# A change to a kernel

A Trainium2 kernel in raw Bass. Each change is traced through the code before it is run; then its result is given, and at the end why.

## The inputs

From the reference program:

~~~python
kernel_name = 'mk_xattn_ffn_d2_seqx_r8_b511b6'
~~~

The reference program's inputs, by name, type and shape:

~~~text
x: float32 [4, 256, 128]
ctx_1024: float32 [4, 512, 128]
mask_BxSxS2_bf1: bool [4, 256, 512]
mask_Bx1xSxS2_ik1: int32 [4, 1, 256, 512]
L0_xattn_Wq: float32 [128, 128]
L0_xattn_Wkv: float32 [128, 256]
L0_xattn_Wo: float32 [128, 128]
L0_ffn_W_r: float32 [128, 128]
L0_ffn_W_k: float32 [128, 128]
L0_ffn_W_v: float32 [128, 128]
L0_ffn_mu_r: float32 [128]
L0_ffn_mu_k: float32 [128]
L1_xattn_wQ_w: float32 [128, 128]
L1_xattn_wQ_b: float32 [128]
L1_xattn_wK_w: float32 [128, 128]
L1_xattn_wK_b: float32 [128]
L1_xattn_wV_w: float32 [128, 128]
L1_xattn_wV_b: float32 [128]
L1_xattn_wO_w: float32 [128, 128]
L1_xattn_wO_b: float32 [128]
L1_ffn_router_w: float32 [8, 128]
L1_ffn_gate_w: float32 [8, 352, 128]
L1_ffn_up_w: float32 [8, 352, 128]
L1_ffn_down_w: float32 [8, 128, 352]
~~~

## The kernel

This version passes the check below. Parts that the changes do not touch are left out, as marked.

~~~python
import concourse.bass as bass
from concourse import mybir
from contextlib import ExitStack
F32 = mybir.dt.float32
BF16 = mybir.dt.bfloat16
I32 = mybir.dt.int32
U32 = mybir.dt.uint32
ALU = mybir.AluOpType
ACT = mybir.ActivationFunctionType
AX_X = mybir.AxisListType.X
P = 128
B, SQ, SK, D = 4, 256, 512, 128
QT, KT = SQ // P, SK // P
TILES = B * QT
TOK = B * SQ
H0, D0 = 2, 64
H1, D1 = 16, 8
SPLIT = 3
ROWS = SPLIT * SPLIT * D1
GH = 4
GROUPS = H1 // GH
UNITS = B * GROUPS
MROWS = 2 * GH
R = MROWS + ROWS
E, I = 8, 352
ITILES = [(0, 128), (128, 128), (256, 96)]
HALF = P // 2
PHASE_BATCHES = (range(B // 2), range(B // 2, B))
PHASE_TOK = tuple(SQ * len(bs) for bs in PHASE_BATCHES)
PHASE_STEPS = tuple((E + (n - E) // HALF + 1) // 2 for n in PHASE_TOK)
PHASE_AT = (0, PHASE_STEPS[0])
STEPS = sum(PHASE_STEPS)
BIN_HALVES = tuple(n // HALF for n in PHASE_TOK)
BINS_ROWS = tuple(HALF * (E * n + 2 * k - n) for n, k in zip(BIN_HALVES, PHASE_STEPS))
EXPERT = 2 * I + 3 * D
STAGES = 7
STAGES_SOONER = 3
BIG = float(2 ** 32)
EPS = 1e-5
VW = D1 + 1
ROW = 2 * D + 1
NO_TOKEN = 1 << 20
YBUFS = 8
W_SIZES = [("Wq0", 128), ("Wk0", 128), ("Wv0", 128), ("Wo0", 256), ("Wr", 128), ("Wk", 128), ("Wv", 128),
           ("wQ", 128), ("wK", 128), ("wV", 128), ("wO", 128), ("router", E), ("mu_r", 1), ("mu_k", 1),
           ("bQ", 1), ("bK", 1), ("bV", 128), ("bO", 128)]
W_FIRST = 3 * 128
C_SIZES = [("ident", 128), ("tri", 128), ("rank8", QT * E), ("floor8", QT * E), ("thresholds", E * BIN_HALVES[0]), ("upto", 64), ("bins", QT * E),
           ("ids", TILES), ("row0", PHASE_STEPS[0]), ("slot_tile", 2 * PHASE_STEPS[0] * E)]
C_FIRST = 128
def columns(sizes):
    at, out = 0, {}
    for name, n in sizes:
        out[name] = (at, at + n)
        at += n
    return out, at
WCOL, WTOT = columns(W_SIZES)
CCOL, CTOT = columns(C_SIZES)
N0 = B * H0 * QT
SLOTS = N0 + 2
PLACE = {name: "A" for name in ("lnT", "q", "PV", "l2T", "rr", "vv", "l3T", "wO", "nT", "lg")}
PLACE |= {name: "M" for name in ("k0_", "wo", "kk", "fm", "oT", "pos", "Q")}
PLACE |= {name: "T" for name in ("v0_", "K", "V")}
MOVED = {}
AHEAD = 2
EARLY_AT = {"Q": 13, "parts": 13, "n0": -7, "q": -5, "k0_": -5, "PV": 5, "kk": 9, "wo": 6, "s2": 6, "n2": 7, "fm": 8, "n3": 12, "l2T": 8}
LATE_AT = {"k2": 9, "V": 4, "l3T": 12, "s0": -8, "rr": 9, "lnT": -6, "v0_": 2, "vv": 11, "s3": 11, "K": 3}
def beside0(offsets, extra):
    out = {u: list(extra.get(u, ())) for u in range(SLOTS)}
    for name, at in offsets.items():
        for b in range(AHEAD if at < 0 else 0, B):
            if 0 <= 4 * b + at < SLOTS:
                out[4 * b + at].append((name, b))
    return out
# ... lines 75 to 77 left out
FIRST_Q = {15: (0, 4), 16: (4, 8), 17: (8, 12)}
LEAD = 6
BINS_FILLED_AT = {(2, 0): 0, (8, 0): 1}
# ... lines 81 to 94 left out
ROWS_TURNED_AT, GATES_AT = (15, 0), (15, 1)
LAST_TURN = (0, 0)
BESIDE2 = {(0, 1): [("oT", 3)], (0, 3): [("wO", 3), ("s4", 3)], (1, 0): [("n4", 3)], (1, 3): [("nT", 3)], (2, 0): [("lg", 3), ("hot", 3)],
           (2, 3): [("pos", 3)], (3, 0): [("tabA", 1)], (3, 3): [("tabB", 1)]}
ROWS_IN_BESIDE = {(13, 2): 0, (13, 3): 1, (14, 1): 2, (14, 2): 3, (14, 3): 4, (15, 0): 5, (15, 2): 6, (15, 3): 7}
ROWS_IN_AT = {3: (8,), 4: (9,), 5: (10, 11), 6: (12,), 7: (13,), 8: (14,), 9: (15,)}
def experts_parts():
    return [(s, part) for s in range(-2, STEPS + 1) for part in range(4)]
def biased(u, j):
    return j == 2 or j == 3 and u < UNITS - 1
def phase_of(b):
    return b // len(PHASE_BATCHES[0])
def scores_at(u):
    return (u + 4, u + 5) if u % 2 == 0 and u + 4 < N0 else ()
# ... lines 109 to 134 left out
def placed(jobs):
    used, out = {}, {}
    for name, at in jobs:
        out[name] = (at, used.get(at, 0))
        used[at] = used.get(at, 0) + 1
    return out, used
JOBS, JOBS_AT = placed(jobs_in_order())
def norms_in_order():
    out = [("s0", 0), ("s0", 1)]
    for u in range(SLOTS):
        out += [n for n in EARLY0[u] + LATE0[u] if n[0] in ("s0", "s2", "s3")]
    for w in range(UNITS):
        for j in range(GH):
            out += [n for n in BESIDE1.get((w, j), []) if n[0] in ("s2", "s3", "s4")]
    return out + [n for at in experts_parts() for n in BESIDE2.get(at, []) if n[0] == "s4"]
NORM = {name: k + 1 for k, name in enumerate(norms_in_order())}
SCALED_BY_POOL = {("n3", 2), ("n2", 3), ("n3", 3), ("n4", 0), ("n4", 1), ("n4", 2)}
NORM_OF = {"n0": "s0", "n2": "s2", "n3": "s3", "n4": "s4"}
def build(nc, x_d, ctxT_d, m0_d, m1_d, m1k_d, w_d, moe_d, c_d, sel_d, out_d):
    scrK = nc.dram_tensor("k_parts_dram", (B, SPLIT, P, SK), BF16, kind="Internal").ap()
    scrQ = nc.dram_tensor("q_parts_dram", (B, SPLIT, P, SQ), BF16, kind="Internal").ap()
    bins_d = [nc.dram_tensor(f"binned{ph}_dram", (n, ROW), F32, kind="Internal").ap() for ph, n in enumerate(BINS_ROWS)]
    with ExitStack() as ctx:
        def sb(name, shape, dt=F32):
            return ctx.enter_context(nc.sbuf_tensor(name, shape, dt))[:]
        def sem(name):
            return ctx.enter_context(nc.semaphore(name))
        ps = ctx.enter_context(nc.psum_tensor("banks", [P, 8, 512], F32))[:]
        PLACES = {f"S{k}": ps[:, k, :] for k in range(4)} | {f"T{k}": ps[:, 4 + k, :] for k in range(2)}
        PLACES |= {"A": ps[:, 6, :], "M": ps[:, 7, :]}
        k_raw = sb("k_region", [P, 16384])
        q_raw = sb("q_region", [P, 8192])
        p_raw = sb("p_region", [P, 8192])
        c_raw = sb("ctx_region", [P, 2048])
        m0b = sb("mask0_bias", [P, TILES * SK], BF16)
        m1b = sb("mask1_bias", [P, TILES, SK], BF16)
        m1kb = sb("mask1_bias_by_key", [P, B, 6, SQ], BF16)
        v1 = sb("values1", [P, B * KT, H1, VW])
        junk = sb("scores_unused", [P, 2, SK], BF16)
        row = sb("token_rows", [P, TILES, ROW])
        lnT = sb("normed_T", [P, TOK])
        w = sb("weights", [P, WTOT])
        cst = sb("constants", [P, CTOT])
        identB = sb("ident_bf", [P, P], BF16)
# ... lines 179 to 201 left out
        def W(name):
            return w[:, WCOL[name][0]:WCOL[name][1]]
        def C(name):
            return cst[:, CCOL[name][0]:CCOL[name][1]]
        def x(t):
            return row[:, t, D:2 * D]
        def ln(t):
            return row[:, t, 0:D]
# ... lines 210 to 213 left out
        m0u = q_raw[:, 1024:2048].bitcast(m0_d.dtype)
# ... lines 215 to 219 left out
        m1ki = k_raw[:, 12288:16384].bitcast(I32).rearrange("p (b t k) -> p b t k", b=B, t=KT)
# ... lines 221 to 237 left out
        hotB = rt[:, 320:352].bitcast(BF16)
        slot_u = rt[:, 640:648].bitcast(U32)
        experts = [rt[0:1, c:c + 2 * n].bitcast(I32) for c, n in zip((848, 868), PHASE_STEPS)]
        row_at = rt[:, 976:976 + STEPS].bitcast(U32)
        x_in = [sem(f"x_in{b}") for b in range(B)]
        ident_in, w0_in, w_in, c_in = sem("ident_in"), sem("w0_in"), sem("w_in"), sem("c_in")
        ctx_in = [sem(f"ctx_in{b}") for b in range(B)]
        m0_in = [sem(f"m0_in{b}") for b in range(B)]
        m1_in, m1k_in = sem("m1_in"), sem("m1k_in")
        full = {k: sem(f"place_full_{k}") for k in PLACES}
        free = {k: sem(f"place_free_{k}") for k in PLACES}
        const_bf, tri_set, ones_set, mix_done, row0_set = sem("const_bf"), sem("tri_set"), sem("ones_set"), sem("mix_done"), sem("row0_set")
        ln0_done, ln2_done, ln3_done, ln4_done = sem("ln0_done"), sem("ln2_done"), sem("ln3_done"), sem("ln4_done")
        dve_step = sem("dve_step")
        half_set, var_ready, rstd_ready = sem("half_set"), sem("var_ready"), sem("rstd_ready")
        m0_conv, m1_conv, m1k_conv = sem("m0_conv"), sem("m1_conv"), sem("m1k_conv")
        m1k_straight = [sem(f"m1k_straight{b}") for b in range(B)]
        bias_set = sem("bias_set")
        exp0 = sem("exp0")
        k_part, k_split, k_wr = sem("k_part"), sem("k_split"), sem("k_wr")
        q_split, q_wr = sem("q_split"), sem("q_wr")
        k_in = [sem(f"k_in{b}") for b in range(B)]
        q_in = [sem(f"q_in{b}") for b in range(B)]
        kact_done = sem("kact_done")
        xb_done = sem("xb_done")
        vones = sem("values_ones")
        nm_hi, rd_done = sem("neg_max1_high"), sem("inv_sum1_done")
        sq_ready, sq_used = sem("score_q_ready"), sem("score_q_used")
        negmax1, max_rows = sem("negmax1"), sem("max_rows")
        st_ready, exp1 = sem("score_k_ready"), sem("exp1")
# ... lines 268 to 279 left out
        def bank(job):
            return PLACES[JOBS[job][0]]
        def half(job):
            return bank(job)[:, 0:SQ]
        def claim(eng, job):
            k, before = JOBS[job]
            if before:
                eng.wait_ge(free[k], before)
        def arrived(eng, job):
            k, before = JOBS[job]
            eng.wait_ge(full[k], before + 1)
        def filled(ins, job):
            ins.then_inc(full[JOBS[job][0]], 1)
        def emptied(ins, job):
            ins.then_inc(free[JOBS[job][0]], 1)
        def copied(eng, job):
            k, before = JOBS[job]
            eng.wait_ge(free[k], before + 1)
        def pipeline(step, first=-2, end=STEPS + 1):
            for s in range(first, end):
                step(s, s % 2, lambda n: 0 <= n < STEPS)
        @block.sync
        def _(sp):
            def rows_of(b):
                return x_d.rearrange("(t p) c -> p t c", p=P)[:, QT * b:QT * (b + 1), :]
            def context(b):
                sp.dma_start(c_raw[:, b * SK:(b + 1) * SK], ctxT_d[:, b * SK:(b + 1) * SK]).then_inc(ctx_in[b], 16)
            sp.dma_start(row[:, 0:QT, D:2 * D], rows_of(0)).then_inc(x_in[0], 16)
            sp.dma_start(ident, c_d[:, 0:C_FIRST]).then_inc(ident_in, 16)
            sp.dma_start(w[:, 0:W_FIRST], w_d[:, 0:W_FIRST]).then_inc(w0_in, 16)
            context(0)
            for b in range(1, B):
                sp.dma_start(row[:, QT * b:QT * (b + 1), D:2 * D], rows_of(b)).then_inc(x_in[b], 16)
            context(1)
            sp.dma_start(w[:, W_FIRST:], w_d[:, W_FIRST:]).then_inc(w_in, 16)
            sp.dma_start(cst[:, C_FIRST:], c_d[:, C_FIRST:]).then_inc(c_in, 16)
            context(2)
            context(3)
            sp.dma_start(m1ki, m1k_d).then_inc(m1k_in, 16)
            sp.dma_start(m1i, m1_d).then_inc(m1_in, 16)
            def keys_out(b):
                sp.wait_ge(k_split, b + 1)
                sp.dma_start(scrK[b].rearrange("i p n -> p i n"), k_parts[:, b % 2, :, :]).then_inc(k_wr, 16)
            def keys_back(b):
                sp.wait_ge(k_wr, 16 * (b + 1))
                sp.dma_start(k_raw[0:MROWS, b * 4096:(b + 1) * 4096].rearrange("p (u n) -> p u n", u=GROUPS),
                             sel_d[0:MROWS, :].unsqueeze(1).broadcast_to([MROWS, GROUPS, GH * SK // 2])).then_inc(k_in[b], 16)
                sp.dma_start(kst[MROWS:R, b * H1 * SK:(b + 1) * H1 * SK],
                             scrK[b].rearrange("i (d h) n -> (i d) (h n)", h=H1).unsqueeze(1)
                             .broadcast_to([SPLIT * D1, SPLIT, H1 * SK])).then_inc(k_in[b], 16)
            def queries_out(b):
                sp.dma_start(q_raw[0:MROWS, b * 2048:(b + 1) * 2048].rearrange("p (u n) -> p u n", u=2),
                             sel_d[MROWS:2 * MROWS, :].unsqueeze(1).broadcast_to([MROWS, 2, 1024])).then_inc(q_in[b], 16)
                sp.wait_ge(q_split, b + 1)
                sp.dma_start(scrQ[b].rearrange("j p n -> p j n"), q_parts).then_inc(q_wr, 16)
                sp.wait_ge(q_wr, 16 * (b + 1))
                for i in range(SPLIT):
                    at = MROWS + i * SPLIT * D1
                    sp.dma_start(qst[at:at + SPLIT * D1, b * H1 * SQ:(b + 1) * H1 * SQ],
                                 scrQ[b].rearrange("j (d h) n -> d j (h n)", h=H1)).then_inc(q_in[b], 16)
            def masks_straight(b):
                sp.wait_ge(m1k_conv, b + 1)
                for half in range(2):
                    r, o = 64 * half, 64 * (half ^ 1)
                    sp.dma_start(m1kb[o:o + 64, b, KT:, :], m1kb[r:r + 64, b, 0:2, :]).then_inc(m1k_straight[b], 16)
            keys_out(0)
            keys_back(0)
            keys_out(1)
            keys_back(1)
            keys_out(2)
            masks_straight(0)
            masks_straight(1)
            arrived(sp, f"S{N0 - 1}")
            sp.wait_ge(m0_conv, TILES - QT)
            queries_out(0)
            keys_out(3)
            sp.wait_ge(m1_conv, B)
            masks_straight(2)
            masks_straight(3)
            keys_back(2)
            arrived(sp, f"PV{B - 1}")
            queries_out(1)
            sp.wait_ge(m1k_conv, B)
            keys_back(3)
            queries_out(2)
            queries_out(3)
            sp.wait_ge(st_ready, 2 * GROUPS * GH)
            sp.dma_start(moe_w[:, 0:7 * EXPERT], moe_d[:, 0:7 * EXPERT]).then_inc(moe_w_in, 16)
            sp.wait_ge(st_ready, 3 * GROUPS * GH)
            sp.dma_start(moe_w[:, 7 * EXPERT:], moe_d[:, 7 * EXPERT:]).then_inc(moe_w_in, 16)
            second = {}
            def whose(ph, steps):
                lo = PHASE_STEPS[ph] + steps[0] - PHASE_AT[ph]
                _, r = nc.values_load_multi_w_load_instructions(experts[ph][:, lo:lo + len(steps)], engines=[sp.engine], min_val=0,
                                                                max_val=E - 1,
                                                                skip_runtime_bounds_check_because="the table is clamped to it")
                for k, s in enumerate(steps):
                    second[s] = r[k]
            def weights_in(s):
                if s >= STAGES:
                    sp.wait_ge(y_ready, s - STAGES + 1)
                sp.dma_start(stage[:, s % STAGES, :], moe_d[:, bass.ds(second[s] * EXPERT, EXPERT)]).then_inc(staged[s % STAGES], 16)
# ... lines 382 to 398 left out
        def _(pool):
            g = nc.gpsimd
            def inverse_root(what, b):
                pool.wait_ge(var_ready, NORM[what, b])
                ts = slice(QT * b, QT * (b + 1))
                g.tensor_tensor(rstd[:, ts], veps[:, ts], mhalf[:, ts], ALU.pow).then_inc(rstd_ready, 1)
                kind = {"s2": "n2", "s3": "n3", "s4": "n4"}.get(what)
                if (kind, b) in SCALED_BY_POOL:
                    pool.wait_ge(rstd_ready, NORM[what, b])
                    for t in range(QT * b, QT * (b + 1)):
                        last = g.tensor_scalar(ln(t), x(t), mv[:, t, 0:1], rstd[:, t:t + 1], ALU.subtract, ALU.mult)
                    last.then_inc({"n2": ln2_done, "n3": ln3_done, "n4": ln4_done}[kind], 1)
            def mask0(t):
                c = slice(t * SK, (t + 1) * SK)
                pool.wait_ge(m0_in[t // QT], 16)
                g.tensor_scalar(m0b[:, c], m0u[:, c], 1.0, -3.4e38, ALU.subtract, ALU.mult).then_inc(m0_conv, 1)
            def split_keys(b):
                f, p = k_rest, k_parts[:, b % 2]
                copied(pool, f"K{b}")
                if b >= 2:
                    pool.wait_ge(k_wr, 16 * (b - 1))
                g.tensor_copy(p[:, 0, :], f).then_inc(k_part, 1)
                pool.wait_ge(k_part, 3 * b + 1)
                g.tensor_tensor(f, f, p[:, 0, :], ALU.subtract).then_inc(k_part, 1)
                pool.wait_ge(k_part, 3 * b + 2)
                g.tensor_copy(p[:, 1, :], f).then_inc(k_part, 1)
                pool.wait_ge(k_part, 3 * b + 3)
                g.tensor_tensor(p[:, 2, :], f, p[:, 1, :], ALU.subtract).then_inc(k_split, 1)
            def output_bias(b):
                pool.wait_ge(w_in, 16)
                pool.wait_ge(ln3_done, b + 1)
                xs = row[:, QT * b:QT * (b + 1), D:2 * D]
                g.tensor_tensor(xs, xs, W("bO").unsqueeze(1).broadcast_to([P, QT, D]), ALU.add).then_inc(xb_done, 1)
            g.memset(mhalf, -0.5).then_inc(half_set, 1)
            g.memset(ln2T[:, 0:1], 0.0).then_inc(row0_set, 1)
            g.memset(onesB, 1.0).then_inc(ones_set, 1)
            pool.wait_ge(half_set, 1)
            inverse_root("s0", 0)
            g.memset(v1[:, :, :, D1], 1.0).then_inc(vones, 1)
            pool.wait_ge(ident_in, 16)
            g.tensor_copy(identB, ident).then_inc(const_bf, 1)
            inverse_root("s0", 1)
            mask0(2)
            mask0(3)
            inverse_root("s0", 2)
            mask0(4)
            pool.wait_ge(c_in, 16)
            g.tensor_copy(triB, C("tri")).then_inc(tri_set, 1)
            g.tensor_copy(binsB, C("bins")).then_inc(tri_set, 1)
# ... lines 448 to 466 left out
            def scatter(b):
                pool.wait_ge(ln4_done, b + 1)
                pool.wait_ge(slot_done, b + 1)
                pool.wait_ge(bins_blank[phase_of(b)], 16)
                for t in range(QT * b, QT * (b + 1)):
                    g.indirect_dma_start(bins_d[phase_of(b)], bass.IndirectOffsetOnAxis(ap=slot_u[:, t:t + 1], axis=0),
                                         row[:, t, :], None).then_inc(scattered, 16)
            def rows_in(s):
                ph = 0 if s < PHASE_AT[1] else 1
                pool.wait_ge(rows_done, 2 * (ph + 1))
                pool.wait_ge(scattered, 16 * QT * (PHASE_BATCHES[ph][-1] + 1))
                g.indirect_dma_start(gin[:, s, :], None, bins_d[ph], bass.IndirectOffsetOnAxis(ap=row_at[:, s:s + 1], axis=0))\
                    .then_inc(gin_in[s], 16)
            def max_rows_to_heads(u):
                copied(pool, f"X{u}")
                first = u * GH * SQ
                src = qst[0:MROWS, first:first + SQ].unsqueeze(1).broadcast_to([MROWS, GH - 1, SQ])
                dst = qst[0:MROWS, first + SQ:first + GH * SQ].rearrange("p (j q) -> p j q", j=GH - 1)
                g.tensor_copy(dst, src).then_inc(max_rows, 1)
            def beside(kind, b):
                if kind in ("s2", "s3", "s4"):
                    inverse_root(kind, b)
                if kind == "n3":
                    output_bias(b)
                if kind == "pos" and b in PHASE_BATCHES[0]:
                    scatter(b)
                if kind == "pos" and b == 2:
                    scatter(b)
            pool.wait_ge(ids_set, 1)
            max_rows_to_heads(0)
            for u in range(UNITS):
# ... lines 498 to 504 left out
            def step(s, par, there):
# ... lines 506 to 512 left out
                if there(s - 1):
                    pool.wait_ge(gin_in[s - 1], 16)
                    pool.wait_ge(y_copied, s)
                    g.indirect_dma_start(out_d, bass.IndirectOffsetOnAxis(ap=gin[:, s - 1, 2 * D:ROW].bitcast(U32), axis=0),
                                         yo[:, (s - 1) % YBUFS, :], None, bounds_check=TOK - 1, oob_is_err=False)\
                        .then_inc(out_done[(s - 1) % YBUFS], 16)
            pipeline(step)
        @block.scalar
        def _(act):
            a = nc.scalar
            def masks_in(b):
                act.dma_start(m0u[:, b * QT * SK:(b + 1) * QT * SK], m0_d[:, b * QT * SK:(b + 1) * QT * SK]).then_inc(m0_in[b], 16)
            def tokens(b):
                return slice(b * SQ, (b + 1) * SQ)
            def beside(kind, b):
                job = f"{kind}{b}"
                if kind == "lnT":
                    arrived(act, job)
                    emptied(a.activation(lnT[:, tokens(b)], half(job), ACT.Copy), job)
                if kind == "q":
                    arrived(act, job)
                    emptied(a.activation(q0T[:, tokens(b)], half(job), ACT.Copy, scale=-float(D0) ** -0.5), job)
                if kind == "k0_":
                    arrived(act, job)
                    emptied(a.activation(k0T[:, b * SK:(b + 1) * SK], bank(job), ACT.Copy), job)
                if kind == "v0_":
                    arrived(act, job)
                    emptied(a.activation(v0[:, b * KT:(b + 1) * KT, :], bank(job).rearrange("p (t c) -> p t c", t=KT), ACT.Copy), job)
                if kind == "K":
                    arrived(act, job)
                    if b >= 1:
                        act.wait_ge(k_split, b)
                    emptied(a.activation(k_rest, bank(job), ACT.Identity, bias=W("bK")), job)
                if kind == "l2T":
                    arrived(act, job)
                    act.wait_ge(row0_set, 1)
                    emptied(a.activation(ln2T[:, 1:SQ + 1], half(job), ACT.Copy), job)
                if kind == "PV":
                    arrived(act, job)
                    emptied(a.activation(lnT[:, tokens(b)], half(job), ACT.Copy), job)
                if kind == "kk":
                    arrived(act, job)
                    if b >= 1:
                        arrived(act, f"vv{b - 1}")
                    emptied(a.activation(kact, half(job), ACT.Relu), job)
                if kind == "rr":
                    arrived(act, job)
                    emptied(a.activation(gate, half(job).rearrange("p (t c) -> p t c", t=QT), ACT.Tanh, scale=0.5), job)
                if kind == "l3T":
                    arrived(act, job)
                    emptied(a.activation(ln3T, half(job), ACT.Copy), job)
                if kind == "oT":
                    arrived(act, job)
                    emptied(a.activation(lnT[:, tokens(b)], half(job), ACT.Copy), job)
                if kind == "nT":
                    arrived(act, job)
                    emptied(a.activation(n3T[:, tokens(b)], half(job), ACT.Copy), job)
            for b in range(B):
                masks_in(b)
            def weights0(u):
                copied(act, f"S{u}")
                a.activation(pr0[:, u % 8, :], pr0[:, u % 8, :], ACT.Exp, bias=mn0[:, u:u + 1], scale=-1.0,
                             accum_out=den0[:, u:u + 1]).then_inc(exp0, 1)
            def weights0_by_key(u):
                b, q, h = u // 4, u // 2 % 2, u % 2
                arrived(act, f"T{u}")
                if b >= 2:
                    arrived(act, f"PV{b - 2}")
                emptied(a.activation(pt0[:, b % 2, h, :, q * P:(q + 1) * P], bank(f"T{u}").rearrange("p (t q) -> p t q", t=KT),
                                     ACT.Copy), f"T{u}")
# ... lines 583 to 594 left out
            def minus_max_rows(u):
                arrived(act, f"X{u}")
                src = half(f"X{u}")[:, 0:P].bitcast(BF16)[0:MROWS, :]
                emptied(a.activation(qst[0:MROWS, u * GH * SQ:u * GH * SQ + SQ], src, ACT.Copy), f"X{u}")
            def copy_out(u):
                arrived(act, f"W{u}")
                if u >= 2:
                    arrived(act, f"O{u - 2}")
                emptied(a.activation(osb[:, u % 2, :], half(f"W{u}"), ACT.Copy), f"W{u}")
            def exps(u, j):
                n = 4 * u + j
                act.wait_ge(st_ready, n + 1)
                if j == 0 and u >= 2:
                    arrived(act, f"W{u - 2}")
                c = 2 * (j % 2)
                a.activation(pt[:, u % 2, j, :, :].rearrange("p (c t) q -> p c (t q)", c=2), ps[:, c:c + 2, :],
                             ACT.Exp, scale=float(D1) ** -0.5).then_inc(exp1, 1)
            def set_bias(u, j):
                b = u // 4
                if u % 4 == 0:
                    act.wait_ge(m1k_straight[b], 32)
                act.wait_ge(exp1, 4 * u + j - 1)
                c = 2 * (j % 2)
                a.activation(ps[:, c:c + 2, :], m1kb[:, b, 2:6, :].rearrange("p (c t) q -> p c (t q)", c=2), ACT.Copy).then_inc(bias_set, 1)
            def gates(n):
                act.wait_ge(gu_ready, n + 1)
                if n >= 2:
                    act.wait_ge(h_done, n - 1)
                a.activation(eg[:, n % 2, :], ps[:, 4 - 2 * (n % 2), 0:I], ACT.Tanh, scale=0.5).then_inc(eg_done, 1)
            def turned_rows(n):
                act.wait_ge(gT_ready, n + 1)
                if n >= 2:
                    act.wait_ge(gu_ready, n - 1)
                a.activation(ginT[:, n % 2, :], ps[:, 0 if n else 4, 0:P], ACT.Copy).then_inc(gT_copied, 1)
            def turned_h(n):
                act.wait_ge(hT_ready, n + 1)
                if n >= 2:
                    act.wait_ge(y_ready, n - 1)
                for k, (c, rows) in enumerate(ITILES):
                    last = a.activation(hT[0:rows, n % 2, k * P:(k + 1) * P], ps[0:rows, 1, k * P:(k + 1) * P], ACT.Copy, scale=0.5)
                last.then_inc(hT_copied, 1)
            def step(s, par, there):
                if there(s + 1):
                    gates(s + 1)
                for kind, b in BESIDE2.get((s, 1), []):
                    beside(kind, b)
                if there(s + 2):
                    turned_rows(s + 2)
                if there(s) and s > 0:
                    turned_h(s)
                for kind, b in BESIDE2.get((s, 2), []) + BESIDE2.get((s, 3), []):
                    beside(kind, b)
            minus_max_rows(0)
            for u in range(UNITS):
                for j in range(GH):
                    if (u, j) in BINS_FILLED_AT:
                        ph = BINS_FILLED_AT[u, j]
                        act.wait_ge(blank_set, 2)
                        act.dma_start(bins_d[ph].rearrange("(s p) c -> p s c", p=P),
                                      blank.unsqueeze(1).broadcast_to([P, BINS_ROWS[ph] // P, ROW])).then_inc(bins_blank[ph], 16)
                    exps(u, j)
                    if j == 1 and u >= 1:
# ... lines 657 to 672 left out
        def _(dve):
            v = nc.vector
            steps = [0]
            def chain(ins):
                steps[0] += 1
                ins.then_inc(dve_step, 1)
                dve.wait_ge(dve_step, steps[0])
            def layer_stats(ts):
                for t in ts:
                    last = v.bn_stats(stats[:, t, :], x(t))
                chain(last)
                for t in ts:
                    last = v.bn_aggr(mv[:, t, :], stats[:, t, :])
                chain(last)
                return v.tensor_scalar(veps[:, ts[0]:ts[-1] + 1], mv[:, ts[0]:ts[-1] + 1, 1], EPS, None, ALU.add)
            def layer_scale(what, b, done):
                dve.wait_ge(rstd_ready, NORM[NORM_OF[what], b])
                for t in range(QT * b, QT * (b + 1)):
                    last = v.tensor_scalar(ln(t), x(t), mv[:, t, 0:1], rstd[:, t:t + 1], ALU.subtract, ALU.mult)
                last.then_inc(done, 1)
            def beside(kind, b):
# ... lines 694 to 700 left out
                if kind == "mix":
                    dve.wait_ge(w_in, 16)
                    chain(v.tensor_scalar(omu[:, :], w[:, WCOL["mu_r"][0]:WCOL["mu_r"][0] + 2], -1.0, 1.0, ALU.mult, ALU.add))
                    for n, (name, mu) in enumerate((("Wk", W("mu_k")), ("Wk", omu[:, 1:2]), ("Wr", W("mu_r")), ("Wr", omu[:, 0:1]))):
                        v.tensor_scalar(mixed[:, n, :], W(name), mu, None, ALU.mult).then_inc(mix_done, 1)
                if kind == "V":
                    arrived(dve, job)
# ... lines 708 to 726 left out
                if kind == "k2":
                    copied(dve, f"kk{b}")
                    v.tensor_tensor(kact, kact, kact, ALU.mult).then_inc(kact_done, 1)
                if kind == "vv":
                    copied(dve, f"rr{b}")
# ... lines 732 to 742 left out
                if kind == "c1":
                    dve.wait_ge(m1_in, 16)
                    v.tensor_scalar(m1b[:, ts[0]:ts[-1] + 1, :], m1i[:, ts[0]:ts[-1] + 1, :], 0.0, -BIG, ALU.is_equal, ALU.mult)\
                        .then_inc(m1_conv, 1)
                if kind == "c1k":
                    dve.wait_ge(m1k_in, 16)
                    v.tensor_scalar(m1kb[:, b, 0:KT, :], m1ki[:, b, :, :], 0.0, -BIG, ALU.is_equal, ALU.mult).then_inc(m1k_conv, 1)
                if kind == "fm":
                    arrived(dve, job)
                    emptied(v.tensor_scalar(fq[:, b % 2, :], half(job), -float(SK) * BIG, None, ALU.is_gt), job)
                    copied(dve, job)
                if kind == "Q":
                    arrived(dve, job)
# ... lines 756 to 786 left out
            def per_tile(c, b):
                return rt[:, c + QT * b:c + QT * (b + 1)]
            def alongside(ins):
                steps[0] += 1
                ins.then_inc(dve_step, 1)
# ... lines 792 to 831 left out
            def table_ends(ph):
                n = BIN_HALVES[ph]
                upto = rt[:, 912:976].rearrange("p (e j) -> p e j", e=E)
                chain(v.reduce_sum(ntile, flags.rearrange("p (e j) -> p e j", e=E), AX_X))
                alongside(v.tensor_scalar(spare, ntile, -1.0, float(n), ALU.mult, ALU.add))
                chain(v.tensor_tensor(upto, ntile.unsqueeze(1).broadcast_to([P, E, E]), C("upto").rearrange("p (e j) -> p e j", e=E), ALU.mult))
                chain(v.reduce_sum(tend, upto, AX_X))
# ... lines 839 to 854 left out
            def masked_min(u):
                b, q = u // 4, u // 2 % 2
                t = QT * b + q
                arrived(dve, f"S{u}")
                if t >= QT:
                    dve.wait_ge(m0_conv, t - QT + 1)
                if u >= 8:
                    arrived(dve, f"T{u - 8}")
                ins = v.tensor_tensor_reduce(out=pr0[:, u % 8, :], in0=bank(f"S{u}"), in1=m0b[:, t * SK:(t + 1) * SK], scale=1.0,
                                             scalar=float("3e38"), op0=ALU.add, op1=ALU.min, accum_out=mn0[:, u:u + 1])
                emptied(ins, f"S{u}")
            def maximum(u, j, q, scores):
                return v.tensor_tensor_reduce(out=junk[:, q, :], in0=scores, in1=m1b[:, QT * (u // 4) + q, :],
                                              scale=1.0, scalar=-3e38, op0=ALU.add, op1=ALU.max,
                                              accum_out=mx1[:, u % 2, q, j:j + 1])
            def first_maximum(n):
                u, j, q = n // 8, n % 8 // 2, n % 2
                arrived(dve, f"QS{n}")
                dve.wait_ge(m1_conv, 1)
                if n >= 2:
                    copied(dve, f"QS{n - 2}")
                emptied(maximum(u, j, q, bank(f"QS{n}")), f"QS{n}")
                if n % 8 == 7:
                    for k in range(n - 3, n + 1):
                        copied(dve, f"QS{k}")
                    minus_maximum(u)
            def minus_maximum(u):
                par = u % 2
                if u >= 2:
                    arrived(dve, f"X{u - 2}")
                v.tensor_scalar(nm1[:, par, :, 0, :], mx1[:, par, :, :], -1.0, None, ALU.mult).then_inc(nm_hi, 1)
                dve.wait_ge(nm_hi, u + 1)
                v.scalar_tensor_tensor(nm1[:, par, :, 1, :], mx1[:, par, :, :], -1.0, nm1[:, par, :, 0, :],
                                       ALU.mult, ALU.subtract).then_inc(negmax1, 1)
# ... lines 889 to 906 left out
            def maxima(h):
                u, j = h // GH, h % GH
                if u % 4 == 0:
                    dve.wait_ge(m1_conv, u // 4 + 1)
                for q in range(QT):
                    dve.wait_ge(sq_ready, 2 * (h - LEAD) + q + 1)
                    maximum(u, j, q, ps[:, 4 + q, :]).then_inc(sq_used, 1)
            def normalise(u):
                par, b, grp = u % 2, u // 4, u % 4
                arrived(dve, f"O{u}")
                src = half(f"O{u}").rearrange("p (q j c) -> p q j c", q=QT, j=GH)
                v.reciprocal(rden[:, par, :, :], src[:, :, :, D1]).then_inc(rd_done, 1)
                dve.wait_ge(rd_done, u + 1)
                dst = otok[:, QT * b:QT * (b + 1), grp * 32:(grp + 1) * 32].rearrange("p q (j d) -> p q j d", j=GH)
                emptied(v.tensor_tensor(dst, src[:, :, :, 0:D1], rden[:, par, :, :].unsqueeze(3).broadcast_to([P, QT, GH, D1]),
                                        ALU.mult), f"O{u}")
# ... lines 923 to 937 left out
            def step(s, par, there):
# ... lines 939 to 943 left out
                if there(s + 1):
# ... lines 945 to 949 left out
                    dve.wait_ge(silu_done, s + 2)
                    v.tensor_tensor(hh[:, nxt, :], ps[:, 5 - 2 * nxt, 0:I], eg[:, nxt, :], ALU.mult).then_inc(h_done, 1)
                for kind, b in BESIDE2.get((s, 2), []):
                    beside(kind, b)
                if there(s - 1):
                    dve.wait_ge(y_ready, s)
                    if s - 1 >= YBUFS:
                        dve.wait_ge(out_done[(s - 1) % YBUFS], 16 * ((s - 1) // YBUFS))
                    v.tensor_tensor(yo[:, (s - 1) % YBUFS, :], ps[:, 6, 0:P], gin[:, s - 1, D:2 * D], ALU.add).then_inc(y_copied, 1)
                for kind, b in BESIDE2.get((s, 3), []):
                    beside(kind, b)
            pipeline(step)
        @block.tensor
        def _(pe):
            m = nc.tensor
            def transposes(job, src, n):
                for t in range(n):
                    last = m.transpose(bank(job)[:, t * P:(t + 1) * P], src(t), ident)
                filled(last, job)
            def by_token(job, src, weight):
                for t in range(QT):
                    last = m.matmul(bank(job)[:, t * P:(t + 1) * P], src(t), W(weight), start=True, stop=True)
                filled(last, job)
            def at(b, t):
                return slice(b * SQ + t * P, b * SQ + (t + 1) * P)
            def context(b):
                pe.wait_ge(ctx_in[b], 16)
                return c_raw[:, b * SK:(b + 1) * SK]
            def values(job, b, weight):
                cx = context(b)
                for t in range(KT):
                    last = m.matmul(bank(job)[:, t * P:(t + 1) * P], cx[:, t * P:(t + 1) * P], W(weight), start=True, stop=True)
                filled(last, job)
            def beside(kind, b):
# ... lines 984 to 1038 left out
                if kind == "fm":
                    pe.wait_ge(m1k_conv, b + 1)
                    pe.wait_ge(ones_set, 1)
                    for t in range(KT):
# ... lines 1043 to 1080 left out
            def scores0(u):
                b, q, h = u // 4, u // 2 % 2, u % 2
                job = f"S{u}"
                claim(pe, job)
                copied(pe, f"q{b}")
                copied(pe, f"k0_{b}")
                r = slice(D0 * h, D0 * (h + 1))
                filled(m.matmul(bank(job), q0T[r, at(b, q)], k0T[r, b * SK:(b + 1) * SK], start=True, stop=True), job)
            def score_q(u, j, q, out):
                return m.matmul(out, qst[0:R, (u * GH + j) * SQ + q * P:(u * GH + j) * SQ + (q + 1) * P],
                                kst[0:R, (u * GH + j) * SK:(u * GH + j + 1) * SK], start=True, stop=True)
            def batch_in(b):
                pe.wait_ge(k_in[b], 32)
                pe.wait_ge(q_in[b], 64)
            pe.wait_ge(ident_in, 16)
            pe.wait_ge(const_bf, 1)
            beside("lnT", 0)
            pe.wait_ge(w0_in, 16)
            beside("k0_", 0)
# ... lines 1100 to 1120 left out
            def scores_q(h):
                u, j = h // GH, h % GH
                if u % 4 == 0 and j == 0:
                    batch_in(u // 4)
                for q in range(QT):
                    n = 2 * (h - LEAD) + q
                    if n >= 2:
                        pe.wait_ge(sq_used, n - 1)
                    else:
                        copied(pe, ("K", "V")[q] + str(B - 1))
                    score_q(u, j, q, ps[:, 4 + q, :]).then_inc(sq_ready, 1)
            def scores_k(u, j):
                b, n = u // 4, 4 * u + j
# ... lines 1134 to 1137 left out
                if u % 4 == 0 and j == 0:
                    pe.wait_ge(m1k_conv, b + 1)
                if n >= 2:
                    pe.wait_ge(exp1, n - 1)
                else:
                    for c in range(2):
                        copied(pe, f"QS{2 * LEAD - 4 + 2 * n + c}")
                first = 2 * (j % 2)
                if biased(u, j):
                    pe.wait_ge(bias_set, 2 * u + j - 1)
                else:
                    for c in range(2):
                        for half in range(2):
                            r = slice(64 * half, 64 * (half + 1))
                            o = slice(64 * (half ^ c), 64 * ((half ^ c) + 1))
                            m.matmul(ps[o, first + c, :], identB[r, r], m1kb[r, b, 2 - 2 * c:4 - 2 * c, :].rearrange("p t q -> p (t q)"),
                                     start=True, stop=False, skip_group_check=True)
                for c in range(2):
                    for t in range(2):
                        k = (u * GH + j) * SK + (2 * c + t) * P
                        last = m.matmul(ps[:, first + c, t * SQ:(t + 1) * SQ], kst[0:R, k:k + P],
                                        qst[0:R, (u * GH + j) * SQ:(u * GH + j + 1) * SQ], start=False, stop=True, skip_group_check=True)
                last.then_inc(st_ready, 1)
# ... lines 1161 to 1173 left out
            def turn_max(u):
                claim(pe, f"X{u}")
                pe.wait_ge(negmax1, u + 1)
                out = half(f"X{u}")[:, 0:P].bitcast(BF16)
                for q in range(QT):
                    last = m.transpose(out[0:MROWS, q * P:(q + 1) * P], nm1[:, u % 2, q, :, :].rearrange("p a j -> p (a j)"), identB)
                filled(last, f"X{u}")
            def turn_out(u):
                claim(pe, f"O{u}")
                copied(pe, f"W{u}")
                transposes(f"O{u}", lambda q: osb[:, u % 2, q * P:(q + 1) * P], QT)
            expert = []
            def load_expert(s):
                ph = s // PHASE_AT[1] if s < STEPS else 1
                ph = min(ph, 1)
                pe.wait_ge(experts_done, ph + 1)
                n = s - PHASE_AT[ph]
                _, r = nc.values_load_multi_w_load_instructions(experts[ph][:, n:n + 1], engines=[pe.engine], min_val=0, max_val=E - 1,
                                                                skip_runtime_bounds_check_because="the table is clamped to it")
                expert.append(r[0])
            def half_weights(s, r, c, n):
                if r == 0:
                    return moe_w[:, bass.ds(expert[s] * EXPERT + c, n)]
                return stage[:, s % STAGES, c:c + n]
# ... lines 1198 to 1211 left out
            def turn_rows(n):
                if n >= 1:
                    pe.wait_ge(gT_copied, n)
                pe.wait_ge(gin_in[n], 16)
                m.transpose(ps[:, 0 if n else 4, 0:P], gin[:, n, 0:D], ident).then_inc(gT_ready, 1)
            def turn_h(n):
                pe.wait_ge(h_done, n + 1)
                if n >= 1:
                    pe.wait_ge(hT_copied, n)
                for k, (c, rows) in enumerate(ITILES):
                    last = m.transpose(ps[0:rows, 1, k * P:(k + 1) * P], hh[:, n % 2, c:c + rows], ident)
                last.then_inc(hT_ready, 1)
            def down(n):
                pe.wait_ge(hT_copied, n + 1)
                if n >= 1:
                    pe.wait_ge(y_copied, n)
                for k, (_, rows) in enumerate(ITILES):
                    first, second = (half_weights(n, r, 2 * I + k * D, D) for r in range(2))
                    c = k * P + HALF
                    m.matmul(ps[0:HALF, 6, 0:P], hT[0:rows, n % 2, c - HALF:c], first[0:rows], start=k == 0, stop=k == 2)
                    last = m.matmul(ps[HALF:P, 6, 0:P], hT[0:rows, n % 2, c:c + HALF], second[0:rows], start=k == 0, stop=k == 2)
                last.then_inc(y_ready, 1)
            def step(s, par, there):
                def amid():
                    if (s, 0) == LAST_TURN:
                        turn_out(UNITS - 1)
                    for kind, b in BESIDE2.get((s, 0), []):
                        beside(kind, b)
# ... lines 1240 to 1280 left out
def kernel(**inputs):
# ... lines 1282 to 1285 left out
    def by_dim(t):
        return t.reshape(t.shape[0], H1, D1).transpose(0, 2, 1).reshape(t.shape[0], D)
    def col(t):
        return t.reshape(D, 1)
# ... lines 1290 to 1305 left out
    def put(name, value):
        const[:, CCOL[name][0]:CCOL[name][1]] = np.asarray(value, np.float32).reshape(-1, CCOL[name][1] - CCOL[name][0])
# ... lines 1308 to 1310 left out
    put("rank8", np.tile(E - e, QT))
    put("floor8", np.tile(0.5 * (e == E - 1), QT))
    put("thresholds", np.tile(HALF * np.arange(BIN_HALVES[0]), E))
    put("upto", e[None, :] <= e[:, None])
    put("bins", np.tile(PHASE_TOK[0] // P * e, QT))
# ... lines 1316 to 1322 left out
    def rows(t):
        return np.ascontiguousarray(t.reshape(TILES, P, SK).transpose(1, 0, 2)).reshape(P, TILES * SK)
    experts = np.zeros((D, E, EXPERT), np.float32)
    experts[:, :, 0:I] = a["L1_ffn_gate_w"].transpose(2, 0, 1)
    experts[:, :, I:2 * I] = a["L1_ffn_up_w"].transpose(2, 0, 1)
    for n, (at, size) in enumerate(ITILES):
        experts[0:size, :, 2 * I + n * D:2 * I + (n + 1) * D] = a["L1_ffn_down_w"][:, :, at:at + size].transpose(2, 0, 1)
    m1 = a["mask_Bx1xSxS2_ik1"].reshape(B, SQ, SK)
    by_key = m1.transpose(0, 2, 1).reshape(B, KT, 2, P // 2, SQ)
    by_key = np.concatenate([by_key[:, KT // 2:, ::-1], by_key[:, :KT // 2]], axis=1)
    arrays = {
        "x_dram": a["x"].reshape(TOK, D),
        "ctxT_dram": a["ctx_1024"].reshape(B * SK, D).T,
        "mask0_dram": rows(a["mask_BxSxS2_bf1"].view(np.uint8)),
        "mask1_dram": rows(m1).reshape(P, TILES, SK),
        "mask1k_dram": by_key.reshape(B * KT, P, SQ).transpose(1, 0, 2),
# ... lines 1339 to 1345 left out
    args = [nc.dram_tensor(k, t.shape, mybir.dt.from_np(t.dtype), kind="ExternalInput").ap() for k, t in arrays.items()]
    out = nc.dram_tensor("out_dram", (TOK, D), F32, kind="ExternalOutput").ap()
# ... lines 1348 to 1351 left out
~~~

## The check

Each version is built for the chip and then run in the instruction-level simulator with its race detector on. The run must end, and the outputs must be finite and agree with the reference within bounds. A version can fail by a data race, a semaphore race, a deadlock, NaN or inf, wrong values, a read of memory that it has not written, or a refusal by the build. The simulator fills memory that was never written with NaN and refuses most reads of bytes that still belong to an earlier tile. The race detector takes semaphore waits and drains, with what follows from them, as order. Queue order serves between TensorE's matmuls and transposes, except in the row-tile case below; on another engine it does not order a compute instruction's write after an earlier compute instruction's read, whatever the distance. It also counts as data races, when nothing orders them, two engines on one PSUM bank and 32-partition quadrant, reads included; two matmuls from different row tiles of one tiling mode into one bank and quadrant; and two Pool instructions in which different Q7 cores both read or both write the same 16 partitions, the cores being counted from each operand's start partition. A wait on an engine's compute instruction covers its earlier compute instructions. Most reads of SBUF or PSUM bytes last written under another tensor's name are refused, padding included.

## Change 1, to the kernel above

~~~diff
--- before.py
+++ after.py
@@ -168,7 +168,7 @@
         c_raw = sb("ctx_region", [P, 2048])
         m0b = sb("mask0_bias", [P, TILES * SK], BF16)
         m1b = sb("mask1_bias", [P, TILES, SK], BF16)
-        m1kb = sb("mask1_bias_by_key", [P, B, 6, SQ], BF16)
+        m1kb = sb("mask1_bias_by_key", [P, B, KT, SQ], BF16)
         v1 = sb("values1", [P, B * KT, H1, VW])
         junk = sb("scores_unused", [P, 2, SK], BF16)
         row = sb("token_rows", [P, TILES, ROW])
@@ -241,8 +241,8 @@
         row_at = rt[:, 976:976 + STEPS].bitcast(U32)
         x_in = [sem(f"x_in{b}") for b in range(B)]
         ident_in, w0_in, w_in, c_in = sem("ident_in"), sem("w0_in"), sem("w_in"), sem("c_in")
-        ctx_in = [sem(f"ctx_in{b}") for b in range(B)]
-        m0_in = [sem(f"m0_in{b}") for b in range(B)]
+        ctx_in = [sem(f"ctx_in{b}") for b in range(B - 1)]
+        m0_in = [sem(f"m0_in{b}") for b in range(2)]
         m1_in, m1k_in = sem("m1_in"), sem("m1k_in")
         full = {k: sem(f"place_full_{k}") for k in PLACES}
         free = {k: sem(f"place_free_{k}") for k in PLACES}
@@ -251,13 +251,13 @@
         dve_step = sem("dve_step")
         half_set, var_ready, rstd_ready = sem("half_set"), sem("var_ready"), sem("rstd_ready")
         m0_conv, m1_conv, m1k_conv = sem("m0_conv"), sem("m1_conv"), sem("m1k_conv")
-        m1k_straight = [sem(f"m1k_straight{b}") for b in range(B)]
         bias_set = sem("bias_set")
         exp0 = sem("exp0")
         k_part, k_split, k_wr = sem("k_part"), sem("k_split"), sem("k_wr")
         q_split, q_wr = sem("q_split"), sem("q_wr")
         k_in = [sem(f"k_in{b}") for b in range(B)]
         q_in = [sem(f"q_in{b}") for b in range(B)]
+        k_ones_in = sem("k_ones_in")
         kact_done = sem("kact_done")
         xb_done = sem("xb_done")
         vones = sem("values_ones")
@@ -302,8 +302,8 @@
         def _(sp):
             def rows_of(b):
                 return x_d.rearrange("(t p) c -> p t c", p=P)[:, QT * b:QT * (b + 1), :]
-            def context(b):
-                sp.dma_start(c_raw[:, b * SK:(b + 1) * SK], ctxT_d[:, b * SK:(b + 1) * SK]).then_inc(ctx_in[b], 16)
+            def context(b, n=1):
+                sp.dma_start(c_raw[:, b * SK:(b + n) * SK], ctxT_d[:, b * SK:(b + n) * SK]).then_inc(ctx_in[b], 16)
             sp.dma_start(row[:, 0:QT, D:2 * D], rows_of(0)).then_inc(x_in[0], 16)
             sp.dma_start(ident, c_d[:, 0:C_FIRST]).then_inc(ident_in, 16)
             sp.dma_start(w[:, 0:W_FIRST], w_d[:, 0:W_FIRST]).then_inc(w0_in, 16)
@@ -313,8 +313,7 @@
             context(1)
             sp.dma_start(w[:, W_FIRST:], w_d[:, W_FIRST:]).then_inc(w_in, 16)
             sp.dma_start(cst[:, C_FIRST:], c_d[:, C_FIRST:]).then_inc(c_in, 16)
-            context(2)
-            context(3)
+            context(2, 2)
             sp.dma_start(m1ki, m1k_d).then_inc(m1k_in, 16)
             sp.dma_start(m1i, m1_d).then_inc(m1_in, 16)
             def keys_out(b):
@@ -322,8 +321,9 @@
                 sp.dma_start(scrK[b].rearrange("i p n -> p i n"), k_parts[:, b % 2, :, :]).then_inc(k_wr, 16)
             def keys_back(b):
                 sp.wait_ge(k_wr, 16 * (b + 1))
-                sp.dma_start(k_raw[0:MROWS, b * 4096:(b + 1) * 4096].rearrange("p (u n) -> p u n", u=GROUPS),
-                             sel_d[0:MROWS, :].unsqueeze(1).broadcast_to([MROWS, GROUPS, GH * SK // 2])).then_inc(k_in[b], 16)
+                if b % 2 == 0:
+                    sp.dma_start(k_raw[0:MROWS, b * 4096:(b + 2) * 4096].rearrange("p (u n) -> p u n", u=2 * GROUPS),
+                                 sel_d[0:MROWS, :].unsqueeze(1).broadcast_to([MROWS, 2 * GROUPS, GH * SK // 2])).then_inc(k_ones_in, 16)
                 sp.dma_start(kst[MROWS:R, b * H1 * SK:(b + 1) * H1 * SK],
                              scrK[b].rearrange("i (d h) n -> (i d) (h n)", h=H1).unsqueeze(1)
                              .broadcast_to([SPLIT * D1, SPLIT, H1 * SK])).then_inc(k_in[b], 16)
@@ -337,25 +337,16 @@
                     at = MROWS + i * SPLIT * D1
                     sp.dma_start(qst[at:at + SPLIT * D1, b * H1 * SQ:(b + 1) * H1 * SQ],
                                  scrQ[b].rearrange("j (d h) n -> d j (h n)", h=H1)).then_inc(q_in[b], 16)
-            def masks_straight(b):
-                sp.wait_ge(m1k_conv, b + 1)
-                for half in range(2):
-                    r, o = 64 * half, 64 * (half ^ 1)
-                    sp.dma_start(m1kb[o:o + 64, b, KT:, :], m1kb[r:r + 64, b, 0:2, :]).then_inc(m1k_straight[b], 16)
             keys_out(0)
             keys_back(0)
             keys_out(1)
             keys_back(1)
             keys_out(2)
-            masks_straight(0)
-            masks_straight(1)
             arrived(sp, f"S{N0 - 1}")
             sp.wait_ge(m0_conv, TILES - QT)
             queries_out(0)
             keys_out(3)
             sp.wait_ge(m1_conv, B)
-            masks_straight(2)
-            masks_straight(3)
             keys_back(2)
             arrived(sp, f"PV{B - 1}")
             queries_out(1)
@@ -410,7 +401,7 @@
                     last.then_inc({"n2": ln2_done, "n3": ln3_done, "n4": ln4_done}[kind], 1)
             def mask0(t):
                 c = slice(t * SK, (t + 1) * SK)
-                pool.wait_ge(m0_in[t // QT], 16)
+                pool.wait_ge(m0_in[1], 16)
                 g.tensor_scalar(m0b[:, c], m0u[:, c], 1.0, -3.4e38, ALU.subtract, ALU.mult).then_inc(m0_conv, 1)
             def split_keys(b):
                 f, p = k_rest, k_parts[:, b % 2]
@@ -521,7 +512,8 @@
         def _(act):
             a = nc.scalar
             def masks_in(b):
-                act.dma_start(m0u[:, b * QT * SK:(b + 1) * QT * SK], m0_d[:, b * QT * SK:(b + 1) * QT * SK]).then_inc(m0_in[b], 16)
+                n = 1 if b == 0 else B - 1
+                act.dma_start(m0u[:, b * QT * SK:(b + n) * QT * SK], m0_d[:, b * QT * SK:(b + n) * QT * SK]).then_inc(m0_in[b], 16)
             def tokens(b):
                 return slice(b * SQ, (b + 1) * SQ)
             def beside(kind, b):
@@ -567,7 +559,7 @@
                 if kind == "nT":
                     arrived(act, job)
                     emptied(a.activation(n3T[:, tokens(b)], half(job), ACT.Copy), job)
-            for b in range(B):
+            for b in range(2):
                 masks_in(b)
             def weights0(u):
                 copied(act, f"S{u}")
@@ -612,10 +604,10 @@
             def set_bias(u, j):
                 b = u // 4
                 if u % 4 == 0:
-                    act.wait_ge(m1k_straight[b], 32)
+                    act.wait_ge(m1k_conv, b + 1)
                 act.wait_ge(exp1, 4 * u + j - 1)
                 c = 2 * (j % 2)
-                a.activation(ps[:, c:c + 2, :], m1kb[:, b, 2:6, :].rearrange("p (c t) q -> p c (t q)", c=2), ACT.Copy).then_inc(bias_set, 1)
+                a.activation(ps[:, c:c + 2, :], m1kb[:, b, :, :].rearrange("p (c t) q -> p c (t q)", c=2), ACT.Copy).then_inc(bias_set, 1)
             def gates(n):
                 act.wait_ge(gu_ready, n + 1)
                 if n >= 2:
@@ -746,7 +738,7 @@
                         .then_inc(m1_conv, 1)
                 if kind == "c1k":
                     dve.wait_ge(m1k_in, 16)
-                    v.tensor_scalar(m1kb[:, b, 0:KT, :], m1ki[:, b, :, :], 0.0, -BIG, ALU.is_equal, ALU.mult).then_inc(m1k_conv, 1)
+                    v.tensor_scalar(m1kb[:, b, :, :], m1ki[:, b, :, :], 0.0, -BIG, ALU.is_equal, ALU.mult).then_inc(m1k_conv, 1)
                 if kind == "fm":
                     arrived(dve, job)
                     emptied(v.tensor_scalar(fq[:, b % 2, :], half(job), -float(SK) * BIG, None, ALU.is_gt), job)
@@ -973,7 +965,7 @@
             def at(b, t):
                 return slice(b * SQ + t * P, b * SQ + (t + 1) * P)
             def context(b):
-                pe.wait_ge(ctx_in[b], 16)
+                pe.wait_ge(ctx_in[min(b, B - 2)], 16)
                 return c_raw[:, b * SK:(b + 1) * SK]
             def values(job, b, weight):
                 cx = context(b)
@@ -1090,7 +1082,8 @@
                 return m.matmul(out, qst[0:R, (u * GH + j) * SQ + q * P:(u * GH + j) * SQ + (q + 1) * P],
                                 kst[0:R, (u * GH + j) * SK:(u * GH + j + 1) * SK], start=True, stop=True)
             def batch_in(b):
-                pe.wait_ge(k_in[b], 32)
+                pe.wait_ge(k_ones_in, 16 * (b // 2 + 1))
+                pe.wait_ge(k_in[b], 16)
                 pe.wait_ge(q_in[b], 64)
             pe.wait_ge(ident_in, 16)
             pe.wait_ge(const_bf, 1)
@@ -1147,11 +1140,8 @@
                     pe.wait_ge(bias_set, 2 * u + j - 1)
                 else:
                     for c in range(2):
-                        for half in range(2):
-                            r = slice(64 * half, 64 * (half + 1))
-                            o = slice(64 * (half ^ c), 64 * ((half ^ c) + 1))
-                            m.matmul(ps[o, first + c, :], identB[r, r], m1kb[r, b, 2 - 2 * c:4 - 2 * c, :].rearrange("p t q -> p (t q)"),
-                                     start=True, stop=False, skip_group_check=True)
+                        m.matmul(ps[:, first + c, :], identB, m1kb[:, b, 2 * c:2 * c + 2, :].rearrange("p t q -> p (t q)"), start=True, stop=False,
+                                 skip_group_check=True)
                 for c in range(2):
                     for t in range(2):
                         k = (u * GH + j) * SK + (2 * c + t) * P
@@ -1328,8 +1318,7 @@
     for n, (at, size) in enumerate(ITILES):
         experts[0:size, :, 2 * I + n * D:2 * I + (n + 1) * D] = a["L1_ffn_down_w"][:, :, at:at + size].transpose(2, 0, 1)
     m1 = a["mask_Bx1xSxS2_ik1"].reshape(B, SQ, SK)
-    by_key = m1.transpose(0, 2, 1).reshape(B, KT, 2, P // 2, SQ)
-    by_key = np.concatenate([by_key[:, KT // 2:, ::-1], by_key[:, :KT // 2]], axis=1)
+    by_key = m1.transpose(0, 2, 1)
     arrays = {
         "x_dram": a["x"].reshape(TOK, D),
         "ctxT_dram": a["ctx_1024"].reshape(B * SK, D).T,
~~~

### Trace

1. Hunks in order.
- `m1kb` goes from [P, B, 6, SQ] to [P, B, KT, SQ], bf16, so it shrinks.
- `ctx_in` drops to three semaphores and `m0_in` to two.
- `m1k_straight` goes and `k_ones_in` arrives.
- `context(b, n=1)` is added, and `context(2, 2)` loads batches 2 and 3.
- `keys_back` writes the selector rows 0..7 for two batches at even b, into `k_raw` columns b*4096 to (b+2)*4096.
- `masks_straight` and its four calls go.
- `mask0` waits on `m0_in[1]`, and `masks_in(1)` loads three batches.
- `set_bias` waits on `m1k_conv` and reads all of `m1kb[:, b]`. `c1k` writes the same slice.
- PE `context` uses `min(b, B - 2)`. `batch_in` waits `k_ones_in`, `k_in` 16 and `q_in` 64.
- `scores_k` uses one 128-row identity matmul per bank instead of two 64-row ones.
- The host `by_key` is the plain transpose.

2. Does the mask layout agree end to end? Formerly slots 0,1 held key tiles 2,3 with their 64-halves swapped, slots 2,3 held tiles 0,1, and slots 4,5 held tiles 2,3 straightened by DMA. Now `by_key.reshape(B * KT, P, SQ).transpose(1, 0, 2)` gives partition p, slot 4b+t, key 128t+p. For c=0 the identity matmul reads slots 0:2 (keys 0..255), and for c=1 slots 2:4 (keys 256..511). The key matmuls use `(2 * c + t) * P`, the same tiles. `set_bias` maps "(c t)" to c*2+t, also the same. The `fm` loop `for t in range(KT)` is partly hidden; its threshold `-float(SK) * BIG` is a count over all keys, and the four slots still hold every key once. The values agree.

3. Is the new matmul legal? `identB` is [128,128] bf16 and the moving operand is [128, 2, 256] = 512 columns. The output is 512 fp32, exactly one bank. `start=True` clears the bank over all four quadrants and sets every bit, and the two following `start=False` matmuls of 256 columns add. R = 8+72 = 80 rows starting at partition 0 sit in the same row tile position as the identity matmul, so both row groups begin at 0. `const_bf` is awaited at the start of PE. With u=0, j=0, `m1k_conv` 1 is awaited before the read.

4. Biased units: ScalarE writes banks 0,1 for j=2 and 2,3 for j=3, and the matmuls there have `start=False`. The PSUM page of the Trainium skill says such a matmul adds where the bit is set, and that ScalarE does not alter the bits. The identity matmuls of j=0 and j=1 set all of them first. `set_bias(0, 2)` waits `m1k_conv` 1 and `exp1` 1. At u=4 it waits 2, and at u=12, 4. The DVE `c1k` operations raise that semaphore once per batch, so the last wait covers batch 3.

5. The mask and context loads. `masks_in(0)` covers columns 0:1024 and `masks_in(1)` covers 1024:4096. `mask0(2)` reads 1024:1536 after `m0_in[1]` is 16. Every Pool `mask0` that is printed has t at least 2, so the index is right; tiles 0 and 1 are converted in lines left out. `context(2, 2)` writes 1024:2048, and PE batches 2 and 3 both wait `ctx_in[2]` at 16, the full count.

6. Selector rows. `keys_back(0)` writes `k_raw[0:8, 0:8192]` viewed as 8 units of 1024 fp32 words, each 2048 bf16 = GH*SK. That matches `sel_d[0:MROWS, :]` repeated 8 times. `keys_back(2)` writes 8192:16384. The key rows go to `kst[MROWS:R]`, which are other partitions. `batch_in(0)` and `(1)` ask for 16, `batch_in(2)` and `(3)` for 32. All k-rows have `k_in[b]` 16 from one DMA. Nothing is left unwritten.

7. Can the wait for `k_ones_in` 16 be filled by the second DMA? The DMA page of the Trainium skill warns that two DMAs in flight on one semaphore can meet an intermediate wait together. Between the two issues SP passes `k_wr` 32, `S{N0 - 1}`, `q_wr` 16, `k_split` 4 and `m1_conv` 4, none of which names the first selector DMA. In time the gap is many microseconds, yet no printed wait orders it. The printed `k_wr` has a similar shape: `keys_out(3)` is issued before SP waits 48, and that version passed with the race detector on. This shows that the check's detector does not object to that shape on one queue, but it does not make the shape safe. The risk stays open, at a low weight.

8. Does the widened write of `keys_back(2)` hit live data? `m1ki` is `k_raw[:, 12288:16384]`, read by `c1k` for b = 0..3 (b=3 reads 15360:16384). The new DMA overwrites partitions 0..7 of 12288:16384. The printed guard `sp.wait_ge(m1k_conv, B)` stands after `queries_out(1)`, too late for this DMA. Formerly only `keys_back(3)` touched those columns, and the removed `masks_straight(3)` also waited `m1k_conv` 4 before `keys_back(2)`.

9. What else could order the last `c1k` before that DMA? SP waits `m1_conv` 4 immediately before. Both semaphores are raised by DVE instructions, and a wait on one DVE instruction covers its earlier ones. If `c1k` of batch 3 stands before the last `c1` in DVE's list, the DMA is ordered; if it stands after, the write races with the read. The places of `c1` and `c1k` are in lines left out. Hints: the `m1ki` load is issued before the `m1i` load, and `fm` on PE needs `c1k` 0 by slot 8, `c1k` 1 by slot 12 and `c1k` 2 by slot 16, while the first `c1` is needed only for the first maxima from slot 15. These favour `c1k` first. Against it, the separate guard before `keys_back(3)` would then be superfluous, though it was already superfluous in the earlier version.

10. Early write of columns 4096:8192, rows 0..7, in `keys_back(0)`. It formerly came after `k_wr` 32 and now comes after 16. What else lives there is in lines left out; the printed aliases `m1ki` and `m0u` do not reach it. The wait between the two formerly separate writes was only for the next key split, so an owner ending exactly there is possible but not indicated.

11. Weighing. Layout, counts, operand shapes and accumulation close. The riskiest access is the selector DMA of `keys_back(2)` over `m1ki`, which rests on `sp.wait_ge(m1_conv, B)` covering the last `c1k` through DVE order. A failure there would be a data race. The shared `k_ones_in` comes next. The forecast leans narrowly to a pass, with the race as the chief alternative.

Verdict before the run: it passes the check (chance of passing: 56 in 100).

### Result

The version failed with a semaphore race.

~~~text
SemaphoreRace: SP (I-89) increments semaphore 162:k_ones_in from 16 to 32 and is not ordered after PE (I-2673)'s wait for it >= 16, which can be met by SP (I-68) (incremented it to 16) and also by this update: on hardware the wait may pass after either.
~~~

## Trying a fix

Step 7 found it: `keys_back(0)` and `keys_back(2)` issue I-68 and I-89, and 162:k_ones_in 16 in `batch_in` (I-2673) orders neither. Each pair needs its semaphore. `k_wr` 48 is waited for after `keys_out(3)` is issued; the patch has SP count all 64 there.

~~~diff
--- before.py
+++ after.py
@@ -258,5 +258,5 @@
         k_in = [sem(f"k_in{b}") for b in range(B)]
         q_in = [sem(f"q_in{b}") for b in range(B)]
-        k_ones_in = sem("k_ones_in")
+        k_ones_in = [sem(f"k_ones_in{n}") for n in range(B // 2)]
         kact_done = sem("kact_done")
         xb_done = sem("xb_done")
@@ -321,8 +321,8 @@
                 sp.dma_start(scrK[b].rearrange("i p n -> p i n"), k_parts[:, b % 2, :, :]).then_inc(k_wr, 16)
             def keys_back(b):
-                sp.wait_ge(k_wr, 16 * (b + 1))
+                sp.wait_ge(k_wr, 16 * (b + 1 if b < 2 else B))
                 if b % 2 == 0:
                     sp.dma_start(k_raw[0:MROWS, b * 4096:(b + 2) * 4096].rearrange("p (u n) -> p u n", u=2 * GROUPS),
-                                 sel_d[0:MROWS, :].unsqueeze(1).broadcast_to([MROWS, 2 * GROUPS, GH * SK // 2])).then_inc(k_ones_in, 16)
+                                 sel_d[0:MROWS, :].unsqueeze(1).broadcast_to([MROWS, 2 * GROUPS, GH * SK // 2])).then_inc(k_ones_in[b // 2], 16)
                 sp.dma_start(kst[MROWS:R, b * H1 * SK:(b + 1) * H1 * SK],
                              scrK[b].rearrange("i (d h) n -> (i d) (h n)", h=H1).unsqueeze(1)
@@ -1083,5 +1083,5 @@
                                 kst[0:R, (u * GH + j) * SK:(u * GH + j + 1) * SK], start=True, stop=True)
             def batch_in(b):
-                pe.wait_ge(k_ones_in, 16 * (b // 2 + 1))
+                pe.wait_ge(k_ones_in[b // 2], 16)
                 pe.wait_ge(k_in[b], 16)
                 pe.wait_ge(q_in[b], 64)
~~~

Each selector semaphore now receives one DMA, so 16 is its full count and no other update can meet the wait. One semaphore is added where the change removed several. `keys_out(3)` is issued before SP waits for 64, so that wait can end. The write of `keys_back(2)` over `m1ki` may still race with the last `c1k`, if DVE's left-out order is unfavourable; a pass is likelier. Chance of passing: 80 in 100.

The patched version passed the check.

The run confirms the split semaphores in the simulator; on a chip the patched version was not run. They cure the fault. The `k_wr` hunk was not tested alone: with 48 the check raised nothing there, so no run shows that SP should count 64, and 64 gives up any overlap of `keys_back(2)` with the landing of `keys_out(3)`. The `m1ki` race did not show; moving `sp.wait_ge(m1k_conv, B)` before `keys_back(2)` would make that order visible in the printed lines.

## Why change 1 failed

For a wait for at least a count, an increment that it did not count is safe when ordered after the wait, or after the increments that it counted. The message states the first half. The Trainium skill's DMA page gives the reason: DMAs from one engine do not complete in issue order, and two in flight on one semaphore can fill a count together. Before the change each batch had its own `k_in[b]`, and PE waited for 32, the full count of its two DMAs. The message says that on hardware the wait may pass after either update; no run on a chip shows it.

The trace in hindsight. The forecast went wrong at step 7. It found the pair and wrote "no printed wait orders it", then gave it "a low weight" because `k_wr` had "a similar shape" and had passed. The comparison was not worked through. Its inference that the detector does not object to that shape on one queue was false: I-68 and I-89 are both issued by SP, and the check objected. For 16 and 32, SP itself passes the `k_wr` wait before it issues the next `keys_out`. Only the 48 has `keys_out(3)` issued ahead of it, and there the waiter is the issuing engine. `k_ones_in` is waited on by PE. Why the check accepts the 48 is not shown by any run.

Step 11 then ranked the two risks the wrong way round: it made the data race over `m1ki` the chief alternative and put the shared `k_ones_in`, which failed, second. The patched version passed with the `m1ki` order untouched, so left-out lines likely supply it, as step 9 leaned; the order of `c1` and `c1k` is not printed.

To carry over. When a change puts several DMAs on one semaphore and a wait counts only the earlier of them, look for what orders the later DMA's increment after that wait or after the increments that it counted. Without such an order, add one, wait for the full count of all of them, or give each its own semaphore.
